# Attention row sums of the second query chunk taken from an fp16 high/low split, with the sum, normalise and output steps moved later in the iteration

A Trainium2 kernel in raw Bass, reviewed for correctness before it was run.

## The reference

~~~python
import numpy as np
import jax
import jax.numpy as jnp
def _softmax(x, axis=-1):
    return jax.nn.softmax(x, axis=axis)
def _gelu(x):
    return jax.nn.gelu(x, approximate=True)
def _silu(x):
    return jax.nn.silu(x)
def _sigmoid(x):
    return jax.nn.sigmoid(x)
def _layernorm(x, axis=-1, eps=1e-05):
    m = jnp.mean(x, axis=axis, keepdims=True)
    v = jnp.var(x, axis=axis, keepdims=True)
    return (x - m) / jnp.sqrt(v + eps)
def _scatter_add(tgt, idx, src, axis=0):
    return tgt.at[idx].add(src)
def _segment_sum(src, seg, n):
    return jax.ops.segment_sum(src, seg, n)
kernel_name = 'mk_hybrid_d1_jaxref_r8_d46229'
def setup_inputs(seed: int=0):
    np.random.seed(seed)
    _w = jnp.asarray
    def _L0_attn_a_setup():
        import jax, jax.numpy as jnp
        import numpy as np
        D = 128
        H = 16
        HD = 64
        AHD = H * HD
        B = 4
        S = 128
        EPS = 1e-05
        SMAX = float(D) ** 0.5
        def _ln(x, s, b):
            mu = jnp.mean(x, axis=-1, keepdims=True)
            var = jnp.mean(jnp.square(x - mu), axis=-1, keepdims=True)
            return (x - mu) * jax.lax.rsqrt(var + EPS) * s + b
        def _forward(x, lnq_s, lnq_b, Wq, bq, lnk_s, lnk_b, Wk, bk, lnv_s, lnv_b, Wv, bv, Wo, bo, lnm_s, lnm_b, W1, b1, W2, b2):
            Bq, Sq, _ = x.shape
            q = (_ln(x, lnq_s, lnq_b) @ Wq + bq).reshape(Bq, Sq, H, HD).transpose(0, 2, 1, 3)
            k = (_ln(x, lnk_s, lnk_b) @ Wk + bk).reshape(Bq, Sq, H, HD).transpose(0, 2, 1, 3)
            v = (_ln(x, lnv_s, lnv_b) @ Wv + bv).reshape(Bq, Sq, H, HD).transpose(0, 2, 1, 3)
            scores = jnp.einsum('bhqd,bhkd->bhqk', q, k) / SMAX
            mask = jnp.triu(jnp.full((Sq, Sq), -999.0, dtype=scores.dtype), k=Sq - 1)
            p = jax.nn.softmax(scores + mask, axis=-1)
            att = jnp.einsum('bhqk,bhkd->bhqd', p, v).transpose(0, 2, 1, 3).reshape(Bq, Sq, AHD)
            h = att @ Wo + bo + x
            y = _ln(h, lnm_s, lnm_b)
            m = jax.nn.gelu(y @ W1 + b1) @ W2 + b2
            return m + h
        key = jax.random.key(seed)
        ks = jax.random.split(key, 7)
        def lin(k, fan_in, fan_out):
            lim = 1.0 / np.sqrt(fan_in)
            kw, kb = jax.random.split(k)
            W = jax.random.uniform(kw, (fan_in, fan_out), minval=-lim, maxval=lim, dtype=jnp.float32)
            b = jax.random.uniform(kb, (fan_out,), minval=-lim, maxval=lim, dtype=jnp.float32)
            return (W, b)
        Wq, bq = lin(ks[0], D, AHD)
        Wk, bk = lin(ks[1], D, AHD)
        Wv, bv = lin(ks[2], D, AHD)
        Wo, bo = lin(ks[3], AHD, D)
        W1, b1 = lin(ks[4], D, 2 * D)
        W2, b2 = lin(ks[5], 2 * D, D)
        x = jax.random.normal(ks[6], (B, S, D), dtype=jnp.float32)
        ones = jnp.ones((D,), jnp.float32)
        zeros = jnp.zeros((D,), jnp.float32)
        return {'x': x, 'lnq_s': ones, 'lnq_b': zeros, 'Wq': Wq, 'bq': bq, 'lnk_s': ones, 'lnk_b': zeros, 'Wk': Wk, 'bk': bk, 'lnv_s': ones, 'lnv_b': zeros, 'Wv': Wv, 'bv': bv, 'Wo': Wo, 'bo': bo, 'lnm_s': ones, 'lnm_b': zeros, 'W1': W1, 'b1': b1, 'W2': W2, 'b2': b2}
    _L0_attn_a_in = _L0_attn_a_setup()
    def _L0_attn_b_setup():
        import jax, jax.numpy as jnp
        import numpy as np
        B, T, D = (4, 256, 128)
        H, Dh = (16, 64)
        key = jax.random.key(seed)
        ks = jax.random.split(key, 5)
        std_qkv = float(np.sqrt(2.0 / (Dh * D)))
        std_o = float(np.sqrt(2.0 / (D * Dh)))
        return {'x': jax.random.normal(ks[0], (B, T, D), dtype=jnp.float32), 'W_Q': jax.random.normal(ks[1], (H, Dh, D), dtype=jnp.float32) * std_qkv, 'b_Q': jnp.zeros((H, Dh), dtype=jnp.float32), 'W_K': jax.random.normal(ks[2], (H, Dh, D), dtype=jnp.float32) * std_qkv, 'b_K': jnp.zeros((H, Dh), dtype=jnp.float32), 'W_V': jax.random.normal(ks[3], (H, Dh, D), dtype=jnp.float32) * std_qkv, 'b_V': jnp.zeros((H, Dh), dtype=jnp.float32), 'W_O': jax.random.normal(ks[4], (H, D, Dh), dtype=jnp.float32) * std_o, 'b_O': jnp.zeros((D,), dtype=jnp.float32)}
    _L0_attn_b_in = _L0_attn_b_setup()
    def _L0_ffn_setup():
        import jax, jax.numpy as jnp
        import numpy as np
        B, S, DIM = (4, 256, 128)
        E, K, HID = (8, 2, 512)
        key = jax.random.key(seed)
        ks = jax.random.split(key, 8)
        init = lambda k, sh: jax.random.normal(k, sh, jnp.float32) * 0.02
        return {'x': jax.random.normal(ks[0], (B, S, DIM), jnp.float32), 'gate_w': init(ks[1], (DIM, E)), 'gate_b': jnp.zeros((E,), jnp.float32), 'w1': init(ks[2], (E, DIM, HID)), 'b1': jnp.zeros((E, HID), jnp.float32), 'w2': init(ks[3], (E, HID, DIM)), 'b2': jnp.zeros((E, DIM), jnp.float32), 'ws1': init(ks[4], (DIM, HID)), 'bs1': jnp.zeros((HID,), jnp.float32), 'ws2': init(ks[5], (HID, DIM)), 'bs2': jnp.zeros((DIM,), jnp.float32)}
    _L0_ffn_in = _L0_ffn_setup()
    _d = {'L0_attn_a_x': _L0_attn_a_in['x'], 'L0_attn_a_lnq_s': _L0_attn_a_in['lnq_s'], 'L0_attn_a_lnq_b': _L0_attn_a_in['lnq_b'], 'L0_attn_a_Wq': _L0_attn_a_in['Wq'], 'L0_attn_a_bq': _L0_attn_a_in['bq'], 'L0_attn_a_lnk_s': _L0_attn_a_in['lnk_s'], 'L0_attn_a_lnk_b': _L0_attn_a_in['lnk_b'], 'L0_attn_a_Wk': _L0_attn_a_in['Wk'], 'L0_attn_a_bk': _L0_attn_a_in['bk'], 'L0_attn_a_lnv_s': _L0_attn_a_in['lnv_s'], 'L0_attn_a_lnv_b': _L0_attn_a_in['lnv_b'], 'L0_attn_a_Wv': _L0_attn_a_in['Wv'], 'L0_attn_a_bv': _L0_attn_a_in['bv'], 'L0_attn_a_Wo': _L0_attn_a_in['Wo'], 'L0_attn_a_bo': _L0_attn_a_in['bo'], 'L0_attn_a_lnm_s': _L0_attn_a_in['lnm_s'], 'L0_attn_a_lnm_b': _L0_attn_a_in['lnm_b'], 'L0_attn_a_W1': _L0_attn_a_in['W1'], 'L0_attn_a_b1': _L0_attn_a_in['b1'], 'L0_attn_a_W2': _L0_attn_a_in['W2'], 'L0_attn_a_b2': _L0_attn_a_in['b2'], 'L0_attn_b_W_Q': _L0_attn_b_in['W_Q'], 'L0_attn_b_b_Q': _L0_attn_b_in['b_Q'], 'L0_attn_b_W_K': _L0_attn_b_in['W_K'], 'L0_attn_b_b_K': _L0_attn_b_in['b_K'], 'L0_attn_b_W_V': _L0_attn_b_in['W_V'], 'L0_attn_b_b_V': _L0_attn_b_in['b_V'], 'L0_attn_b_W_O': _L0_attn_b_in['W_O'], 'L0_attn_b_b_O': _L0_attn_b_in['b_O'], 'L0_ffn_gate_w': _L0_ffn_in['gate_w'], 'L0_ffn_gate_b': _L0_ffn_in['gate_b'], 'L0_ffn_w1': _L0_ffn_in['w1'], 'L0_ffn_b1': _L0_ffn_in['b1'], 'L0_ffn_w2': _L0_ffn_in['w2'], 'L0_ffn_b2': _L0_ffn_in['b2'], 'L0_ffn_ws1': _L0_ffn_in['ws1'], 'L0_ffn_bs1': _L0_ffn_in['bs1'], 'L0_ffn_ws2': _L0_ffn_in['ws2'], 'L0_ffn_bs2': _L0_ffn_in['bs2']}
    _x0 = _d['L0_attn_a_x']
    _d['L0_attn_a_x'] = jax.random.normal(jax.random.fold_in(jax.random.key(seed), 1), (2, 1024, 128), dtype=_x0.dtype)
    del _x0
    return _d
def reference(L0_attn_a_x, L0_attn_a_lnq_s, L0_attn_a_lnq_b, L0_attn_a_Wq, L0_attn_a_bq, L0_attn_a_lnk_s, L0_attn_a_lnk_b, L0_attn_a_Wk, L0_attn_a_bk, L0_attn_a_lnv_s, L0_attn_a_lnv_b, L0_attn_a_Wv, L0_attn_a_bv, L0_attn_a_Wo, L0_attn_a_bo, L0_attn_a_lnm_s, L0_attn_a_lnm_b, L0_attn_a_W1, L0_attn_a_b1, L0_attn_a_W2, L0_attn_a_b2, L0_attn_b_W_Q, L0_attn_b_b_Q, L0_attn_b_W_K, L0_attn_b_b_K, L0_attn_b_W_V, L0_attn_b_b_V, L0_attn_b_W_O, L0_attn_b_b_O, L0_ffn_gate_w, L0_ffn_gate_b, L0_ffn_w1, L0_ffn_b1, L0_ffn_w2, L0_ffn_b2, L0_ffn_ws1, L0_ffn_bs1, L0_ffn_ws2, L0_ffn_bs2):
    def _L0_attn_a_ref(x, lnq_s, lnq_b, Wq, bq, lnk_s, lnk_b, Wk, bk, lnv_s, lnv_b, Wv, bv, Wo, bo, lnm_s, lnm_b, W1, b1, W2, b2):
        import jax, jax.numpy as jnp
        import numpy as np
        D = 128
        H = 16
        HD = 64
        AHD = H * HD
        B = 4
        S = 128
        EPS = 1e-05
        SMAX = float(D) ** 0.5
        def _ln(x, s, b):
            mu = jnp.mean(x, axis=-1, keepdims=True)
            var = jnp.mean(jnp.square(x - mu), axis=-1, keepdims=True)
            return (x - mu) * jax.lax.rsqrt(var + EPS) * s + b
        def _forward(x, lnq_s, lnq_b, Wq, bq, lnk_s, lnk_b, Wk, bk, lnv_s, lnv_b, Wv, bv, Wo, bo, lnm_s, lnm_b, W1, b1, W2, b2):
            Bq, Sq, _ = x.shape
            q = (_ln(x, lnq_s, lnq_b) @ Wq + bq).reshape(Bq, Sq, H, HD).transpose(0, 2, 1, 3)
            k = (_ln(x, lnk_s, lnk_b) @ Wk + bk).reshape(Bq, Sq, H, HD).transpose(0, 2, 1, 3)
            v = (_ln(x, lnv_s, lnv_b) @ Wv + bv).reshape(Bq, Sq, H, HD).transpose(0, 2, 1, 3)
            scores = jnp.einsum('bhqd,bhkd->bhqk', q, k) / SMAX
            mask = jnp.triu(jnp.full((Sq, Sq), -999.0, dtype=scores.dtype), k=Sq - 1)
            p = jax.nn.softmax(scores + mask, axis=-1)
            att = jnp.einsum('bhqk,bhkd->bhqd', p, v).transpose(0, 2, 1, 3).reshape(Bq, Sq, AHD)
            h = att @ Wo + bo + x
            y = _ln(h, lnm_s, lnm_b)
            m = jax.nn.gelu(y @ W1 + b1) @ W2 + b2
            return m + h
        return _forward(x, lnq_s, lnq_b, Wq, bq, lnk_s, lnk_b, Wk, bk, lnv_s, lnv_b, Wv, bv, Wo, bo, lnm_s, lnm_b, W1, b1, W2, b2)
    def _L0_attn_b_ref(x, W_Q, b_Q, W_K, b_K, W_V, b_V, W_O, b_O):
        import jax, jax.numpy as jnp
        import numpy as np
        B, T, D = (4, 256, 128)
        H, Dh = (16, 64)
        Q = jnp.einsum('btd,hkd->bthk', x, W_Q) + b_Q
        K = jnp.einsum('btd,hkd->bthk', x, W_K) + b_K
        V = jnp.einsum('btd,hkd->bthk', x, W_V) + b_V
        d_head = W_Q.shape[1]
        scores = jnp.einsum('bqhk,bshk->bhqs', Q, K) / jnp.sqrt(jnp.asarray(d_head, x.dtype))
        attn = jax.nn.softmax(scores, axis=-1)
        out_h = jnp.einsum('bhqs,bshk->bqhk', attn, V)
        return jnp.einsum('bqhk,hdk->bqd', out_h, W_O) + b_O
    def _L0_ffn_ref(x, gate_w, gate_b, w1, b1, w2, b2, ws1, bs1, ws2, bs2):
        import jax, jax.numpy as jnp
        import numpy as np
        B, S, DIM = (4, 256, 128)
        E, K, HID = (8, 2, 512)
        orig_shape = x.shape
        xf = x.reshape(-1, DIM)
        logits = xf @ gate_w + gate_b
        top_w, top_i = jax.lax.top_k(logits, K)
        gw = jax.nn.softmax(top_w, axis=-1).astype(xf.dtype)
        combine = (gw[:, :, None] * jax.nn.one_hot(top_i, E, dtype=xf.dtype)).sum(axis=1)
        out = jnp.zeros_like(xf)
        for e in range(E):
            h = jax.nn.gelu(xf @ w1[e] + b1[e], approximate=False)
            out = out + combine[:, e:e + 1] * (h @ w2[e] + b2[e])
        shared = jax.nn.gelu(xf @ ws1 + bs1, approximate=False) @ ws2 + bs2
        return (out + shared).reshape(orig_shape)
    x = L0_attn_a_x
    x = x + _L0_attn_a_ref(_layernorm(x, axis=-1), L0_attn_a_lnq_s, L0_attn_a_lnq_b, L0_attn_a_Wq, L0_attn_a_bq, L0_attn_a_lnk_s, L0_attn_a_lnk_b, L0_attn_a_Wk, L0_attn_a_bk, L0_attn_a_lnv_s, L0_attn_a_lnv_b, L0_attn_a_Wv, L0_attn_a_bv, L0_attn_a_Wo, L0_attn_a_bo, L0_attn_a_lnm_s, L0_attn_a_lnm_b, L0_attn_a_W1, L0_attn_a_b1, L0_attn_a_W2, L0_attn_a_b2)
    x = x + _L0_ffn_ref(_layernorm(x, axis=-1), L0_ffn_gate_w, L0_ffn_gate_b, L0_ffn_w1, L0_ffn_b1, L0_ffn_w2, L0_ffn_b2, L0_ffn_ws1, L0_ffn_bs1, L0_ffn_ws2, L0_ffn_bs2)
    x = x + _L0_attn_b_ref(_layernorm(x, axis=-1), L0_attn_b_W_Q, L0_attn_b_b_Q, L0_attn_b_W_K, L0_attn_b_b_K, L0_attn_b_W_V, L0_attn_b_b_V, L0_attn_b_W_O, L0_attn_b_b_O)
    x = x + _L0_ffn_ref(_layernorm(x, axis=-1), L0_ffn_gate_w, L0_ffn_gate_b, L0_ffn_w1, L0_ffn_b1, L0_ffn_w2, L0_ffn_b2, L0_ffn_ws1, L0_ffn_bs1, L0_ffn_ws2, L0_ffn_bs2)
    return x
_drawn_inputs = setup_inputs
def setup_inputs(seed=0):
    import zlib
    import numpy as np
    out = dict(_drawn_inputs(seed))
    spreads = {'L0_attn_a_lnq_s': (1.0, 0.6),
     'L0_attn_a_lnq_b': (0.0, 0.8),
     'L0_attn_a_lnk_s': (1.0, 0.6),
     'L0_attn_a_lnk_b': (0.0, 0.8),
     'L0_attn_a_lnv_s': (1.0, 0.6),
     'L0_attn_a_lnv_b': (0.0, 0.498),
     'L0_attn_a_lnm_s': (1.0, 0.6),
     'L0_attn_a_lnm_b': (0.0, 0.646),
     'L0_attn_b_b_Q': (0.0, 0.8),
     'L0_attn_b_b_K': (0.0, 0.8),
     'L0_attn_b_b_V': (0.0, 0.299),
     'L0_attn_b_b_O': (0.0, 0.1),
     'L0_ffn_gate_b': (0.0, 0.1),
     'L0_ffn_b1': (0.0, 0.477),
     'L0_ffn_b2': (0.0, 0.1),
     'L0_ffn_bs1': (0.0, 0.361),
     'L0_ffn_bs2': (0.0, 0.1)}
    factors = {'L0_attn_a_Wq': 8.0,
     'L0_attn_a_bq': 8.0,
     'L0_attn_a_Wk': 8.0,
     'L0_attn_a_bk': 8.0,
     'L0_attn_a_Wv': 3.158,
     'L0_attn_a_bv': 3.048,
     'L0_attn_a_bo': 5.11,
     'L0_attn_a_b1': 5.677,
     'L0_attn_a_b2': 2.918,
     'L0_attn_b_W_Q': 8.0,
     'L0_attn_b_W_K': 8.0,
     'L0_attn_b_W_V': 8.0}
    for name, (base, spread) in spreads.items():
        noise = np.random.default_rng([zlib.crc32(name.encode()), seed]).standard_normal(out[name].shape)
        drawn = base * np.exp(spread * noise) if base else spread * noise
        out[name] = jnp.asarray(drawn.astype(out[name].dtype))
    for name, factor in factors.items():
        out[name] = (out[name] * factor).astype(out[name].dtype)
    return out
~~~

## The kernel before

This version passed the check below.

Parts that the change does not touch are left out, as marked.

~~~python
from contextlib import ExitStack
import concourse.bass as bass
from concourse import mybir
F32 = mybir.dt.float32
F16 = mybir.dt.float16
U32 = mybir.dt.uint32
ALU = mybir.AluOpType
ACT = mybir.ActivationFunctionType
AX = mybir.AxisListType
P = 128
B, S, D = 2, 1024, 128
TOK = B * S
NT = TOK // P
NG = TOK // 512
H, HD = 16, 64
PAIRS = H // 2
NIT = PAIRS * B
KT = S // P
NC = S // 512
U = NC * KT
E, HID = 8, 512
NE = E + 1
HT = HID // P
WS = 64.0
EPS = 1e-5
MASK = -999.0
SCALE_A = float(D) ** -0.5
SCALE_B = float(HD) ** -0.5
QB, KB, KA, QA = range(4)
QH, KL, KH, QL = range(4)
NM = KT * 2
AHEAD = 11
M_STEPS = {3: 1, 4: 1, 5: 1, 6: 2, 7: 1, 8: 2, 9: 1, 10: 1, 11: 1, 12: 1, 13: 2, 14: 1, 15: 1}
M_STEPS_FIRST = {7: 1, 8: 2, 9: 2, 10: 2, 11: 2, 12: 2, 13: 2, 14: 2, 15: 1}
def extras(u, first, last):
    out = []
    lead = 4 if first else 0
    if first and u < 4:
        out += [("N", i) for i in ((AHEAD,), (AHEAD + 1,), (AHEAD + 2,), (AHEAD + 3, AHEAD + 4))[u]]
    if not last:
        if u == lead:
            out.append(("Q", 0))
        if u == lead + 1:
            out.append(("K", 0))
        if u == lead + 2:
            out.append(("V", 0))
    if not first:
        if u == 2:
            out.append(("L", 1))
        if u == 7:
            out.append(("Y", 1))
    if u == (5 if first else 3):
        out.append(("T", 1))
    if u == 10:
        out.append(("L", 0))
    if not last:
        steps = M_STEPS_FIRST if first else M_STEPS
        done = sum(n for v, n in steps.items() if v < u)
        out += [("M", done + i) for i in range(steps.get(u, 0))]
        if u == (13 if first else 10):
            out.append(("T", 0))
    if 2 <= u < 6 and not first:
        out.append(("R", 4 + u - 2))
    if 10 <= u < 14:
        out.append(("R", u - 10))
    if u == U - 1:
        out.append(("Y", 0))
    return out
PROLOGUE = [("Q", 0), ("K", 0)] + [("M", i) for i in range(NM // 2)] + [("T", 0), ("V", 0)] + \
    [("M", i) for i in range(NM // 2, AHEAD)]
def ring_of(first, last):
    return [x for u in range(U) for x in extras(u, first, last) if x[0] not in "LR"]
PRO = len(PROLOGUE)
R0 = len(ring_of(True, False))
R1 = len(ring_of(False, False))
def at(n, value):
    return isinstance(n, int) and n == value
def ring_base(n, first):
    return PRO if first else n * R1 + (PRO + R0 - R1)
def build(nc, t, out):
    with ExitStack() as ctx:
        def sb(name, shape, dt):
            return ctx.enter_context(nc.sbuf_tensor(name, shape, dt))
        def sem(name):
            return ctx.enter_context(nc.semaphore(name))
        ps = ctx.enter_context(nc.psum_tensor("ps", [P, 8, 512], F32))
        x = sb("x", [P, NT, D], F32)
        xn = sb("xn", [P, NT, D], F32)
        xs = [sb(f"xs{v}", [P, 2, TOK], F16) for v in range(3)]
        xT32 = xs[1][:].rearrange("p a n -> p (a n)").bitcast(F32)
        wh = sb("wh", [P, 3, H * HD], F16)
        wl = sb("wl", [P, 3, H * HD], F16)
        wo = sb("wo", [P, PAIRS, D], F32)
        bqk = sb("bqk", [P, 2, PAIRS], F32)
# ... lines 95 to 100 left out
        stage = sb("stage", [P, 3, 2 * HID], F32)
        fb2s = stage[0:2, 0, :].bitcast(F16)[:, 0:NE * D]
        fb1 = sb("fb1", [P, NE, HT], F32)
        gw = sb("gw", [P, E], F32)
        gwh = sb("gwh", [P, E], F16)
        gwl = sb("gwl", [P, E], F16)
        gb = sb("gb", [P, E], F32)
        ln_sb = sb("ln_sb", [P, 4, 2], F32)
        mw1 = sb("mw1", [P, 2 * D], F32)
        mw2 = sb("mw2", [P, 2, D], F32)
        mb1 = sb("mb1", [P, 2], F32)
        mb2 = sb("mb2", [P, D], F32)
        ident = sb("ident", [P, P], F32)
        ident16 = sb("ident16", [P, P], F16)
        ones = sb("ones", [P, P], F32)
        ones16 = sb("ones16", [P, P], F16)
        mfirst = sb("mfirst", [1, P], F16)
        iota = sb("iota", [P, E], F32)
        pair = sb("pair", [P, 4, S], F16)
        heads = [sb(f"heads{b}", [P, 2, 4, S], F16) for b in range(2)]
        vb = [sb(f"vb{b}", [P, KT, P], F32) for b in range(2)]
        pt = sb("pt", [P, 4, 2, 512], F32)
        acc = sb("acc", [P, NC, 2, 512], F32)
        f = sb("f", [P, 2, S], F32)
        ou = sb("ou", [P, NC, 512], F32)
        att = sb("att", [P, NC, 512], F32)
        mxp = sb("mxp", [P, KT, 2, 2], F32)
        mtmp = sb("mtmp", [P, NC, 4, 2], F32)
        mneg = sb("mneg", [P, NC, 2, 4], F16)
        mrow = sb("mrow", [8, NC, P], F16)
        spare = sb("spare", [P, 4], F32)
        now_b1 = sb("now_b1", [P, HT], F32)
        st = sb("st", [P, NT, 6], F32)
        mv = sb("mv", [P, NT, 2], F32)
        var = sb("var", [P, NT], F32)
        std = sb("std", [P, NT], F32)
        rstd = sb("rstd", [P, NT], F32)
        var2 = sb("var2", [P, NT], F32)
        std2 = sb("std2", [P, NT], F32)
        rstd2 = sb("rstd2", [P, NT], F32)
        ix8 = sb("ix8", [P, NT, 8], U32)
        ixf = sb("ixf", [P, NT, 2], F32)
# ... lines 143 to 181 left out
        class Norm:
            STEPS = 14
            def __init__(self, name, src, dst, before, twice=None):
                self.src, self.dst, self.before, self.twice = src, dst, before, twice
                self.stats = sem(name + "_norm_stats")
# ... lines 187 to 196 left out
            def dve_stats(self, e, g):
# ... lines 198 to 204 left out
                r = slice(4 * g, 4 * g + 4)
                nc.vector.tensor_scalar(var[:, r], mv[:, r, 1], EPS, None, ALU.add).then_inc(self.stats, 1)
            def act_root(self, e, g):
                e.wait_ge(self.stats, 9 * g + 9)
                nc.scalar.activation(std[:, 4 * g:4 * g + 4], var[:, 4 * g:4 * g + 4], ACT.Sqrt).then_inc(self.root, 1)
            def dve_norm(self, e, g):
# ... lines 211 to 213 left out
                for i in range(4 * g, 4 * g + 4):
                    nc.vector.tensor_scalar(self.dst[:, i, :], self.src[:, i, :], mv[:, i, 0:1], rstd[:, i:i + 1],
                                            ALU.subtract, ALU.mult).then_inc(self.done, 1)
            def dve_stats2(self, e, g):
                r = slice(4 * g, 4 * g + 4)
# ... lines 219 to 221 left out
                e.wait_ge(self.var2, 3 * g + 2)
                nc.vector.tensor_scalar(var2[:, r], var2[:, r], EPS, None, ALU.add).then_inc(self.var2, 1)
            def act_root2(self, e, g):
                e.wait_ge(self.var2, 3 * g + 3)
# ... lines 226 to 234 left out
        class Turn:
            def __init__(self, name, norm, variants, banks, free=None, scratch=(), uses=range(4)):
                self.norm, self.variants, self.banks = norm, variants, banks
                self.free = free or {}
# ... lines 239 to 246 left out
            def number(self, g, v):
                return (g // 2) * 2 * self.n + 2 * v + g % 2
            def ready(self, g, v=-1):
                return (self.lo if self.split else self.f32), self.number(g, v % self.n) + 1
            def out32(self, g, v):
# ... lines 252 to 276 left out
            def dve(self, e, g, v=0):
# ... lines 278 to 281 left out
                e.wait_ge(self.f32, q + 1)
                nc.vector.tensor_tensor(lo, self.out32(g, v), hi, ALU.subtract).then_inc(self.lo, 1)
        class Attention:
            def __init__(self, name, scale, masked, xq, xk, xv, y, turn, w_sem, wo_sem, rows, last_bank):
# ... lines 286 to 293 left out
                self.wsplit_lo = s("w_low")
                self.y_init = s("y_init")
                self.ring_full = s("ring_full")
                self.f_ready = s("f_ready")
                self.hi_ready = s("hi_ready")
                self.lo_ready = s("lo_ready")
                self.v_ready = s("v_ready")
                self.max_ready = s("max_ready")
                self.mtmp_ready = s("mtmp_ready")
                self.mneg_ready = s("mneg_ready")
                self.mrow_ready = s("mrow_ready")
                self.assembled = s("assembled")
                self.max_rows = [s(f"max_rows{c}") for c in range(NC)]
                self.scores = s("scores")
                self.probs = s("probs")
                self.pv = s("pv")
                self.summed = s("summed")
                self.o_copied = s("o_copied")
                self.sums = s("sums")
                self.rec_ready = s("rec_ready")
                self.att_ready = s("att_ready")
                self.y_added = s("y_added")
            def freed(self, use, n):
                kind, i = use
                if kind == "Q" or kind == "K":
                    return self.f_ready, 2 * (n + 1) + (1 if kind == "Q" else 2)
                if kind == "V":
                    return self.v_ready, n + 2
                if kind == "M":
                    return self.max_ready, NM * (n + 1) + i + 1
                if kind == "N":
                    return self.max_ready, NM * n + i + 1
                if kind == "T":
                    return self.mrow_ready, (2 * (n + 1) + 1 if i == 0 else 2 * n + 2)
                if kind == "Y":
                    return self.y_added, (2 * n + 1 if i == 0 else 2 * n)
                raise ValueError(kind)
            def slot(self, number, parity):
                k = 2 * ((number + parity) % 2)
                return ps[:, k:k + 2, :]
            def pe(self, e):
                uses = PROLOGUE
                for k, use in enumerate(uses):
                    if use[0] in "QKV":
                        v = "QKV".index(use[0])
                        e.wait_ge(*self.turn.ready(1, min(v, self.turn.n - 1)))
                        e.wait_ge(self.wsplit_lo, v + 1)
                    if k >= 2:
                        e.wait_ge(*self.freed(uses[k - 2], -1))
                    self.pe_use(e, use, -1, 0, 1, k)
                    if use == ("M", 1):
# ... lines 345 to 347 left out
                if self.masked:
                    e.wait_ge(loads["mask"], 16 * B)
                e.wait_ge(self.turn.f32, self.turn.number(2, self.turn.n - 1) + 1)
                self.pe_iteration(e, 0, 0, 0, True, False)
                with e.Fori(0, NIT // 2 - 1) as j:
                    self.pe_iteration(e, 2 * j + 1, j, 1, False, False)
                    self.pe_iteration(e, 2 * j + 2, j + 1, 0, False, False)
                self.pe_iteration(e, NIT - 1, PAIRS - 1, 1, False, True)
                self.pe_pv(e, NIT - 1, 1, U - 1)
            def pe_last_sums(self, e):
                self.pe_sums(e, NIT, 1)
            def pe_last_y(self, e):
                self.pe_y(e, NIT, 1, self.last_y, PAIRS - 1)
            def pe_iteration(self, e, n, p, b, first, last):
                uses = ring_of(first, last)
                before = PROLOGUE if first else ring_of(at(n, 1), False)
                chain = [(x, n - 1 if not first else -1) for x in before[-2:]] + [(x, n) for x in uses]
                k = 0
                for u in range(U):
                    c, kt = divmod(u, KT)
                    if u == 0:
                        e.wait_ge(self.assembled, 96 * (n + 1))
                        e.wait_ge(self.max_rows[0], 32 * (n + 1))
                    if kt == 0 and c == 1:
                        e.wait_ge(self.max_rows[1], 32 * (n + 1))
                    for h in range(2):
                        if not (first and u == 0):
                            e.wait_ge(self.probs, 2 * U * n + 2 * u + h - 1)
                        self.pe_scores(e, b, h, c, kt)
                    multiplied = False
                    for use in extras(u, first, last) + [None]:
                        if use is None or use == ("Y", 0):
                            if not multiplied:
                                if u > 0:
                                    self.pe_pv(e, n, b, u - 1)
                                elif not first:
                                    self.pe_pv(e, n - 1, 1 - b, U - 1)
                                multiplied = True
                            if use is None:
                                continue
                        if use[0] == "L":
                            self.pe_sums(e, n, use[1])
                        if use[0] in "LR":
                            continue
                        if first and use == ("Q", 0):
                            e.wait_ge(*self.turn.ready(3))
                        e.wait_ge(*self.freed(*chain[k]))
                        self.pe_use(e, use, n, p, b, k)
                        k += 1
            def pe_use(self, e, use, n, p, b, k):
                kind, i = use
                slot = self.ring_slot(n, b, k)
                p1, b1 = p + b if not at(n, -1) else 0, 1 - b
                if kind in "QK":
                    self.pe_qk(e, "QK".index(kind), p1, b1, slot)
                elif kind == "V":
                    self.pe_v(e, p1, b1, slot)
                elif kind in "MN":
                    e.wait_ge(self.hi_ready, 2 * n + (4 if kind == "M" else 2))
                    self.pe_m(i, slot)
                elif kind == "T":
                    e.wait_ge(self.mneg_ready, 2 * (n + 1) + 1 if i == 0 else 2 * n + 2)
                    nc.tensor.transpose(slot[0:8, 0, 0:64].bitcast(F16),
                                        mneg[:, i].rearrange("p h t -> p (h t)"), ident16[:]).then_inc(self.ring_full, 1)
                elif kind == "Y":
                    self.pe_y(e, n, i, slot, p if i == 0 else p + b - 1)
            def ring_slot(self, n, b, k):
# ... lines 415 to 449 left out
            def pe_scores(self, e, b, h, c, kt):
                hb = heads[b]
                keys, queries = slice(P * kt, P * kt + P), slice(512 * c, 512 * c + 512)
                o = ps[:, 4 + h, :]
                rows = HD + 3 if self.masked else HD + 1
                nc.tensor.matmul(o, hb[:, h, KA, keys], hb[:, h, QA, queries], start=True, stop=False)
                last = nc.tensor.matmul(o, hb[0:rows, h, KB, keys], hb[0:rows, h, QB, queries],
                                        start=False, stop=True)
                last.then_inc(self.scores, 1)
            def pe_pv(self, e, n, b, u):
                c, kt = divmod(u, KT)
                e.wait_ge(self.probs, 2 * U * n + 2 * u + 2)
                if u == 0:
                    e.wait_ge(self.v_ready, n + 1)
                if kt == 0 and not (at(n, 0) and c == 0):
                    e.wait_ge(self.o_copied, 2 * n + c)
                for h in range(2):
                    last = nc.tensor.matmul(ps[HD * h:HD * h + HD, 6, :], vb[b][:, kt, HD * h:HD * h + HD], pt[:, u % 4, h, :],
                                            start=(kt == 0), stop=(kt == KT - 1), skip_group_check=True)
                last.then_inc(self.pv, 1)
            def pe_sums(self, e, n, i):
                chunk = 2 * n if i == 0 else 2 * n - 1
                e.wait_ge(self.summed, 7 * chunk + 7)
                if not (at(n, 0) and i == 0):
                    e.wait_ge(self.rec_ready, 4 * chunk)
                for h in range(2):
                    last = nc.tensor.matmul(ps[HD * h:HD * h + HD, 7, :], ones[:, 0:HD], acc[:, i, h, :],
                                            start=True, stop=True, skip_group_check=True)
                last.then_inc(self.sums, 1)
            def pe_y(self, e, n, i, slot, p):
                e.wait_ge(self.att_ready, 2 * n + 1 if i == 0 else 2 * n)
                for k in range(4):
                    last = nc.tensor.matmul(slot[:, 0, P * k:P * k + P], att[:, i, P * k:P * k + P],
                                            wo[:, p, :] if isinstance(p, int) else wo[:, bass.ds(p, 1), :].rearrange("p a n -> p (a n)"),
                                            start=True, stop=True)
                last.then_inc(self.ring_full, 1)
            def act_prologue(self, e):
                for k, use in enumerate(PROLOGUE):
                    self.act_use(e, use, -1, 0, 1, k, k)
                    if ("act", use) in self.between:
                        self.between["act", use](e)
            def act(self, e):
                self.act_prologue(e)
                e.wait_ge(self.lo_ready, 2)
                for v in range(self.turn.n):
                    for g in (2, 3):
                        self.turn.act(e, g, v)
                self.act_iteration(e, 0, 0, 0, True, False)
                with e.Fori(0, NIT // 2 - 1) as j:
                    self.act_iteration(e, 2 * j + 1, j, 1, False, False)
                    self.act_iteration(e, 2 * j + 2, j + 1, 0, False, False)
                self.act_iteration(e, NIT - 1, PAIRS - 1, 1, False, True)
                self.act_copy_o(e, NIT - 1, 1)
            def act_weights(self, e, which=range(3)):
                e.wait_ge(self.w_sem, 16 * 5)
                for i in which:
                    nc.scalar.activation(wh[:, i, :], self.raw_weights(i), ACT.Copy, scale=WS).then_inc(self.wsplit_hi, 1)
            def act_iteration(self, e, n, p, b, first, last):
                k, base = 0, ring_base(n, first)
                for u in range(U):
                    self.act_exp(e, n, u, first)
                    for use in extras(u, first, last):
                        if use[0] not in "LR":
                            self.act_use(e, use, n, p, b, k, base + k)
                            k += 1
                    if u == 0 and not first:
                        self.act_copy_o(e, n - 1, 1)
                    if u == KT:
                        self.act_copy_o(e, n, 0)
                    if last and ("act", u) in self.beside:
                        self.beside["act", u](e)
            def act_exp(self, e, n, u, first):
                if not (first and u < 4):
                    e.wait_ge(self.pv, U * n + u - 3)
                    if u >= 4:
                        c, kt = divmod(u - 4, KT)
                        e.wait_ge(self.summed, 14 * n + 7 * c + max(kt, 1))
                    else:
                        e.wait_ge(self.summed, 14 * n - 14 + 7 + U // 2 - 4 + u)
                for h in range(2):
                    e.wait_ge(self.scores, 2 * U * n + 2 * u + h + 1)
                    nc.scalar.activation(pt[:, u % 4, h, :], ps[:, 4 + h, :], ACT.Exp,
                                         scale=self.scale).then_inc(self.probs, 1)
            def act_use(self, e, use, n, p, b, k, number):
                kind, _ = use
                if kind not in "QK":
                    return
                slot = self.ring_slot(n, b, k)
                which = "QK".index(kind)
                p1 = p + b if not at(n, -1) else 0
# ... lines 540 to 552 left out
            def act_copy_o(self, e, n, c):
# ... lines 554 to 556 left out
                elif not at(n, 0):
                    e.wait_ge(self.att_ready, 2 * n - 1)
                nc.scalar.activation(ou[:, c, :], ps[:, 6, :], ACT.Copy).then_inc(self.o_copied, 1)
            def dve_weights(self, e, which=range(3)):
                for i in which:
                    e.wait_ge(self.wsplit_hi, i + 1)
                    nc.vector.scalar_tensor_tensor(out=wl[:, i, :], in0=self.raw_weights(i), scalar=WS, in1=wh[:, i, :],
                                                   op0=ALU.mult, op1=ALU.subtract).then_inc(self.wsplit_lo, 1)
            def dve(self, e):
                for k, use in enumerate(PROLOGUE):
                    self.dve_use(e, use, -1, 0, 1, k, k)
                    if ("dve", use) in self.between:
                        self.between["dve", use](e)
                for v in range(self.turn.n):
                    for g in (2, 3):
                        self.turn.dve(e, g, v)
                e.wait_ge(self.wo_sem, 32)
                y = self.y
                nc.vector.tensor_tensor(y[:], y[:], bo[:].rearrange("p (a n) -> p a n", a=1).broadcast_to([P, NT, D]),
                                        ALU.add).then_inc(self.y_init, 1)
                self.dve_iteration(e, 0, 0, 0, True, False)
                with e.Fori(0, NIT // 2 - 1) as j:
                    self.dve_iteration(e, 2 * j + 1, j, 1, False, False)
                    self.dve_iteration(e, 2 * j + 2, j + 1, 0, False, False)
                self.dve_iteration(e, NIT - 1, PAIRS - 1, 1, False, True)
            def dve_last_normalise(self, e):
                for piece in range(4):
                    self.dve_normalise(e, NIT, 1, piece)
            def dve_last_y(self, e):
                self.dve_add_y(e, NIT, 1, 1, self.last_y, NIT * R1 + (PRO + R0 - R1) - self.ahead + 1)
            ahead = R1 - len(ring_of(False, True))
            def raw_weights(self, i):
                return (acc[:, 0].rearrange("p h n -> p (h n)"), acc[:, 1].rearrange("p h n -> p (h n)"),
                        ou[:].rearrange("p c n -> p (c n)"))[i]
            def dve_iteration(self, e, n, p, b, first, last):
                k, base = 0, ring_base(n, first)
                for u in range(U):
                    for use in extras(u, first, last):
                        if use[0] == "L":
                            continue
                        if use[0] == "R":
                            self.dve_normalise(e, n, *divmod(use[1], 4))
                            continue
                        self.dve_use(e, use, n, p, b, k, base + k)
                        k += 1
                    if last and ("dve", u) in self.beside:
                        self.beside["dve", u](e)
            def dve_use(self, e, use, n, p, b, k, number):
                kind, i = use
                slot = self.ring_slot(n, b, k)
                if kind in "QK":
                    which = "QK".index(kind)
                    done = 2 * (n + 1) + which + 1
                    hi, lo = (pair[:, s, :] for s in ((QH, QL), (KH, KL))[which])
                    e.wait_ge(self.f_ready, done)
                    nc.vector.tensor_tensor(lo, f[:, which, :], hi, ALU.subtract).then_inc(self.lo_ready, 1)
                    return
                e.wait_ge(self.ring_full, number + 1)
# ... lines 615 to 623 left out
                elif kind in "MN":
                    m = n + 1 if kind == "M" else n
                    t_, half = divmod(i, 2)
                    nc.vector.tensor_reduce(mxp[:, t_, :, half], slot, AX.X, ALU.max).then_inc(self.max_ready, 1)
                    if t_ % 4 == 3 and half == 1:
                        c = t_ // 4
# ... lines 630 to 635 left out
                elif kind == "T":
                    m = n + 1 if i == 0 else n
                    if not (at(m, 0)):
                        e.wait_ge(self.max_rows[i], 32 * m)
                    nc.vector.tensor_copy(mrow[:, i, :], slot[0:8, 0, 0:64].bitcast(F16)).then_inc(self.mrow_ready, 1)
                elif kind == "Y":
                    self.dve_add_y(e, n, i, b if i == 0 else 1 - b, slot, None)
            def dve_normalise(self, e, n, i, piece):
                chunk = 2 * n if i == 0 else 2 * n - 1
                if piece == 0:
                    e.wait_ge(self.sums, chunk + 1)
                cols = slice(P * piece, P * piece + P)
                nc.vector.reciprocal(att[:, i, cols], ps[:, 7, cols]).then_inc(self.rec_ready, 1)
                if piece == 3:
                    e.wait_ge(self.rec_ready, 4 * chunk + 4)
                    e.wait_ge(self.o_copied, chunk + 1)
                    nc.vector.tensor_tensor(att[:, i, :], ou[:, i, :], att[:, i, :], ALU.mult).then_inc(self.att_ready, 1)
            def dve_add_y(self, e, n, i, b, slot, full):
# ... lines 654 to 664 left out
            Y_DONE = 2 * NIT
# ... lines 666 to 670 left out
            def pool_iteration(self, e, n):
                for c in range(NC):
                    if not at(n, 0):
                        e.wait_ge(self.sums, 2 * (n - 1) + c + 1)
                    for kt in range(1, KT):
                        u = KT * c + kt
                        e.wait_ge(self.probs, 2 * U * n + 2 * u + 2)
                        one = pt[:, (u - 1) % 4] if kt == 1 else acc[:, c]
                        if kt > 1:
                            e.wait_ge(self.summed, 14 * n + 7 * c + kt - 1)
                        nc.gpsimd.tensor_tensor(acc[:, c], one, pt[:, u % 4], ALU.add).then_inc(self.summed, 1)
            def sp(self, e):
                self.sp_assemble(e, 0, 0)
# ... lines 684 to 707 left out
        class Mlp:
            def __init__(self, turn, attn):
                self.turn, self.attn = turn, attn
                self.up = sem("mlp_up")
# ... lines 712 to 716 left out
            def pe_up(self, e, g):
                if g == 0:
                    e.wait_ge(loads["mlp"], 16 * 4)
                e.wait_ge(self.turn.f32, g + 1)
                for i in range(2):
                    k = 2 * g + i
                    if k == 0:
                        e.wait_ge(self.attn.probs, 2 * U * NIT)
                    elif k == 1:
                        e.wait_ge(self.attn.o_copied, 2 * NIT)
                    else:
                        e.wait_ge(self.gelu, k - 1)
# ... lines 729 to 748 left out
            def dve_h(self, e, g):
                e.wait_ge(self.x_b2, 1)
                e.wait_ge(self.attn.y_added, 2 * NIT - 3 + g)
                xg = x[:, 4 * g:4 * g + 4, :]
                nc.vector.tensor_tensor(xg, xg, xn[:, 4 * g:4 * g + 4, :], ALU.add).then_inc(self.x_h, 1)
# ... lines 754 to 759 left out
        class Moe:
            def __init__(self, name, turn):
                self.turn = turn
                def s(what):
# ... lines 764 to 775 left out
            NK = NE * NG
            G_LG, G_MAX = 1, 1 + NT
            G_IDX = 1 + 2 * NT
            G_D = G_IDX + 2
            G_END = G_D + 9
# ... lines 781 to 789 left out
            def pe(self, e, after):
                self.pe_down(e, 0, 2)
                e.wait_ge(*self.turn.ready(NG - 1))
                self.pe_gate(e)
                self.pe_up(e, 0, 3, False)
# ... lines 795 to 807 left out
            def pe_up(self, e, ex, c, start):
                for i in range(HT):
# ... lines 810 to 817 left out
                    nc.tensor.matmul(ps[:, i, :], hi, xs[0][:, 1, cols], start=False, stop=False)
                    nc.tensor.matmul(ps[:, i, :], lo, xs[0][:, 0, cols], start=False, stop=True).then_inc(self.up, 1)
            def pe_down(self, e, ex, c):
                k = 4 * ex + c
# ... lines 822 to 902 left out
            def dve_gate(self, e):
# ... lines 904 to 916 left out
                nc.vector.tensor_copy(ixf[:], ix8[:, :, 0:2]).then_inc(g, 1)
                nc.vector.tensor_tensor(gd[:], mx8[:, :, 1], mx8[:, :, 0], ALU.subtract).then_inc(g, 1)
            def dve_gate_weights(self, e):
                g = self.gate
                e.wait_ge(self.gexp, 1)
                n = self.G_D
                nc.vector.tensor_scalar(gden[:], ge[:], 1.0, None, ALU.add).then_inc(g, 1)
                e.wait_ge(g, n + 1)
                nc.vector.reciprocal(g1[:], gden[:]).then_inc(g, 1)
# ... lines 926 to 937 left out
                e.wait_ge(g, n + 8)
                nc.vector.tensor_scalar(combs[:], comb[:], 1.0 / WS, None, ALU.mult).then_inc(g, 1)
                e.wait_ge(g, self.G_END)
            def dve_expert(self, e, ex):
# ... lines 942 to 944 left out
            def dve_split(self, e, ex, c, start):
# ... lines 946 to 948 left out
                for i in range(HT):
# ... lines 950 to 954 left out
                    else:
                        nc.vector.tensor_copy(hs[:, 0, i, :], src).then_inc(self.hi, 1)
                        e.wait_ge(self.hi, n)
                    nc.vector.tensor_tensor(hs[:, 1, i, :], src, hs[:, 0, i, :], ALU.subtract).then_inc(self.lo, 1)
            def dve_combine(self, e, ex, c):
                k = 4 * ex + c
# ... lines 961 to 1006 left out
        def act_expert_weights(e, ex):
            e.wait_ge(staged[ex % 3], 32 * (ex // 3 + 1))
            nc.scalar.activation(w1h[:, ex, :], stage[:, ex % 3, 0:HID], ACT.Copy, scale=WS).then_inc(w_hi, 1)
            nc.scalar.activation(w2h[:, ex, :], stage[:, ex % 3, HID:2 * HID], ACT.Copy, scale=WS).then_inc(w_hi, 1)
        def dve_expert_weights(e, ex):
            for i, (hi, lo) in enumerate(((w1h, w1l), (w2h, w2l))):
                e.wait_ge(w_hi, 2 * ex + i + 1)
                nc.vector.scalar_tensor_tensor(out=lo[:, ex, :], in0=stage[:, ex % 3, HID * i:HID * i + HID], scalar=WS,
                                               in1=hi[:, ex, :], op0=ALU.mult, op1=ALU.subtract).then_inc(w_lo, 1)
        def act_small_weights(e):
            e.wait_ge(loads["gate"], 16 * 2)
            e.wait_ge(loads["ffn"], 16 * 3)
            nc.scalar.activation(gwh[:], gw[:], ACT.Copy, scale=WS).then_inc(small_hi, 1)
            nc.scalar.activation(fb2h, fb2, ACT.Copy, scale=WS).then_inc(small_hi, 1)
        def dve_small_weights(e):
            e.wait_ge(small_hi, 2)
            nc.vector.scalar_tensor_tensor(out=gwl[:], in0=gw[:], scalar=WS, in1=gwh[:], op0=ALU.mult, op1=ALU.subtract)\
                .then_inc(small_lo, 1)
            nc.vector.tensor_scalar(fb2h, fb2h, ident[0:2, 1:2], None, ALU.mult).then_inc(small_hi, 1)
            e.wait_ge(small_hi, 3)
            nc.vector.scalar_tensor_tensor(out=fb2s, in0=fb2, scalar=WS, in1=fb2h, op0=ALU.mult, op1=ALU.subtract)\
                .then_inc(small_lo, 1)
        WEIGHT_STEP = {0: 0, 1: 1, 2: 2, 7: 3, 8: 4, 9: 5, 12: 6, 13: 7, 14: 8}
# ... lines 1030 to 1053 left out
        def _(sp):
# ... lines 1055 to 1061 left out
            for b in range(B):
                sp.dma_start(heads[b][HD + 1:HD + 3, :, QB:KB + 1, :], t["mrows"]).then_inc(loads["mask"], 16)
            for ex in range(3):
                load_expert(sp, ex)
# ... lines 1066 to 1087 left out
        def _(pool):
            nc.gpsimd.memset(ones[:], 1.0).then_inc(const_ready, 1)
            pool.wait_ge(const_ready, 1)
            nc.gpsimd.memset(spare[:], 0.0).then_inc(const_ready, 1)
            pool.wait_ge(const_ready, 2)
            nc.gpsimd.memset(ones16[:], 1.0).then_inc(const_ready, 1)
            pool.wait_ge(const_ready, 3)
            for b in range(B):
                nc.gpsimd.memset(heads[b][HD:HD + 1, :, KB, :], 1.0).then_inc(rows_ready, 1)
                pool.wait_ge(rows_ready, b + 1)
            attn_a.pool(pool)
            pool.wait_ge(moe1.down, Moe.NK)
            for b in range(B):
                nc.gpsimd.memset(heads[b][HD:HD + 1, :, KB, :], 1.0).then_inc(rows_ready, 1)
                pool.wait_ge(rows_ready, B + b + 1)
            attn_b.pool(pool)
        @block.scalar
        def _(act):
# ... lines 1106 to 1155 left out
            norm_f2.act_root(act, 2)
            act.wait_ge(attn_b.summed, 14 * NIT - 2)
            moe2.act_offsets(act, 0)
            moe2.act_chunk(act, 0, 0)
            turn_f2.act(act, 2)
            act.wait_ge(attn_b.summed, 14 * NIT)
            moe2.act_chunk(act, 0, 1)
            norm_f2.act_root(act, 3)
# ... lines 1164 to 1245 left out
        def _(pe):
# ... lines 1247 to 1286 left out
            pe.wait_ge(turn_f2.lo, 1)
            pe.wait_ge(attn_b.y_added, 2 * NIT - 1)
            moe2.pe_up(pe, 0, 0, True)
            attn_b.pe_last_sums(pe)
# ... lines 1291 to 1300 left out
def kernel(**inputs):
# ... lines 1302 to 1315 left out
    arrays = {
        "x": a["attn_a_x"],
        "ident": np.eye(128, dtype=np.float32), "ident16": np.eye(128, dtype=np.float16),
        "mrows": mrows, "mfirst": first, "iota": np.tile(np.arange(E, dtype=np.float32), (128, 1)),
# ... lines 1320 to 1335 left out
    for name, v in arrays.items():
        v = np.ascontiguousarray(v)
        feeds[f"in_{name}"] = v
        aps[name] = nc.dram_tensor(f"in_{name}", v.shape, _mybir.dt.from_np(v.dtype), kind="ExternalInput").ap()
    out = nc.dram_tensor("out_0", (B, S, D), _mybir.dt.float32, kind="ExternalOutput").ap()
# ... lines 1341 to 1344 left out
~~~

## The change

The softmax denominators of the second 512-query chunk came from fp32 matmuls of `ones` with `acc`, which are slow on the tensor engine. Here ScalarE rounds `acc[:, 1]` to fp16, VectorE forms the remainder, and the tensor engine adds both halves into bank 7 with fp16 matmuls against `ones16`. New schedule entries H and S place the two split steps at u = 2 and 3. The sum, the normalise pieces and the Y product of that chunk move two steps later, and the multiply-and-Y ordering in `pe_iteration` is rewritten more simply through `pe_extra`.

~~~diff
--- before.py
+++ after.py
@@ -45,10 +45,14 @@
         if u == lead + 2:
             out.append(("V", 0))
     if not first:
         if u == 2:
+            out.append(("H", 1))
+        if u == 3:
+            out.append(("S", 1))
+        if u == 4:
             out.append(("L", 1))
-        if u == 7:
+        if u == 9:
             out.append(("Y", 1))
     if u == (5 if first else 3):
         out.append(("T", 1))
     if u == 10:
@@ -58,19 +62,19 @@
         done = sum(n for v, n in steps.items() if v < u)
         out += [("M", done + i) for i in range(steps.get(u, 0))]
         if u == (13 if first else 10):
             out.append(("T", 0))
-    if 2 <= u < 6 and not first:
-        out.append(("R", 4 + u - 2))
+    if 4 <= u < 8 and not first:
+        out.append(("R", 4 + u - 4))
     if 10 <= u < 14:
         out.append(("R", u - 10))
     if u == U - 1:
         out.append(("Y", 0))
     return out
 PROLOGUE = [("Q", 0), ("K", 0)] + [("M", i) for i in range(NM // 2)] + [("T", 0), ("V", 0)] + \
     [("M", i) for i in range(NM // 2, AHEAD)]
 def ring_of(first, last):
-    return [x for u in range(U) for x in extras(u, first, last) if x[0] not in "LR"]
+    return [x for u in range(U) for x in extras(u, first, last) if x[0] not in "HSLR"]
 PRO = len(PROLOGUE)
 R0 = len(ring_of(True, False))
 R1 = len(ring_of(False, False))
 def at(n, value):
@@ -120,8 +124,9 @@
         heads = [sb(f"heads{b}", [P, 2, 4, S], F16) for b in range(2)]
         vb = [sb(f"vb{b}", [P, KT, P], F32) for b in range(2)]
         pt = sb("pt", [P, 4, 2, 512], F32)
         acc = sb("acc", [P, NC, 2, 512], F32)
+        accs = sb("accs", [P, 2, 2, 512], F16)
         f = sb("f", [P, 2, S], F32)
         ou = sb("ou", [P, NC, 512], F32)
         att = sb("att", [P, NC, 512], F32)
         mxp = sb("mxp", [P, KT, 2, 2], F32)
@@ -308,8 +313,10 @@
                 self.probs = s("probs")
                 self.pv = s("pv")
                 self.summed = s("summed")
                 self.o_copied = s("o_copied")
+                self.acc_hi = s("acc_high")
+                self.acc_lo = s("acc_low")
                 self.sums = s("sums")
                 self.rec_ready = s("rec_ready")
                 self.att_ready = s("att_ready")
                 self.y_added = s("y_added")
@@ -373,28 +380,28 @@
                     for h in range(2):
                         if not (first and u == 0):
                             e.wait_ge(self.probs, 2 * U * n + 2 * u + h - 1)
                         self.pe_scores(e, b, h, c, kt)
-                    multiplied = False
-                    for use in extras(u, first, last) + [None]:
-                        if use is None or use == ("Y", 0):
-                            if not multiplied:
-                                if u > 0:
-                                    self.pe_pv(e, n, b, u - 1)
-                                elif not first:
-                                    self.pe_pv(e, n - 1, 1 - b, U - 1)
-                                multiplied = True
-                            if use is None:
-                                continue
-                        if use[0] == "L":
-                            self.pe_sums(e, n, use[1])
-                        if use[0] in "LR":
-                            continue
-                        if first and use == ("Q", 0):
-                            e.wait_ge(*self.turn.ready(3))
-                        e.wait_ge(*self.freed(*chain[k]))
-                        self.pe_use(e, use, n, p, b, k)
-                        k += 1
+                    uses_now = extras(u, first, last)
+                    for use in uses_now:
+                        if use != ("Y", 0):
+                            k = self.pe_extra(e, use, n, p, b, k, chain, first)
+                    if u > 0:
+                        self.pe_pv(e, n, b, u - 1)
+                    elif not first:
+                        self.pe_pv(e, n - 1, 1 - b, U - 1)
+                    if ("Y", 0) in uses_now:
+                        k = self.pe_extra(e, ("Y", 0), n, p, b, k, chain, first)
+            def pe_extra(self, e, use, n, p, b, k, chain, first):
+                if use[0] == "L":
+                    self.pe_sums(e, n, use[1])
+                if use[0] in "HSLR":
+                    return k
+                if first and use == ("Q", 0):
+                    e.wait_ge(*self.turn.ready(3))
+                e.wait_ge(*self.freed(*chain[k]))
+                self.pe_use(e, use, n, p, b, k)
+                return k + 1
             def pe_use(self, e, use, n, p, b, k):
                 kind, i = use
                 slot = self.ring_slot(n, b, k)
                 p1, b1 = p + b if not at(n, -1) else 0, 1 - b
@@ -468,14 +475,23 @@
                                             start=(kt == 0), stop=(kt == KT - 1), skip_group_check=True)
                 last.then_inc(self.pv, 1)
             def pe_sums(self, e, n, i):
                 chunk = 2 * n if i == 0 else 2 * n - 1
-                e.wait_ge(self.summed, 7 * chunk + 7)
+                if i == 0:
+                    e.wait_ge(self.summed, 7 * chunk + 7)
+                else:
+                    e.wait_ge(self.acc_lo, n)
                 if not (at(n, 0) and i == 0):
                     e.wait_ge(self.rec_ready, 4 * chunk)
-                for h in range(2):
-                    last = nc.tensor.matmul(ps[HD * h:HD * h + HD, 7, :], ones[:, 0:HD], acc[:, i, h, :],
-                                            start=True, stop=True, skip_group_check=True)
+                if i == 0:
+                    for h in range(2):
+                        last = nc.tensor.matmul(ps[HD * h:HD * h + HD, 7, :], ones[:, 0:HD], acc[:, i, h, :],
+                                                start=True, stop=True, skip_group_check=True)
+                else:
+                    for half in range(2):
+                        for h in range(2):
+                            last = nc.tensor.matmul(ps[HD * h:HD * h + HD, 7, :], ones16[:, 0:HD], accs[:, half, h, :],
+                                                    start=(half == 0), stop=(half == 1), skip_group_check=True)
                 last.then_inc(self.sums, 1)
             def pe_y(self, e, n, i, slot, p):
                 e.wait_ge(self.att_ready, 2 * n + 1 if i == 0 else 2 * n)
                 for k in range(4):
@@ -499,8 +515,9 @@
                     self.act_iteration(e, 2 * j + 1, j, 1, False, False)
                     self.act_iteration(e, 2 * j + 2, j + 1, 0, False, False)
                 self.act_iteration(e, NIT - 1, PAIRS - 1, 1, False, True)
                 self.act_copy_o(e, NIT - 1, 1)
+                self.act_split_sums(e, NIT)
             def act_weights(self, e, which=range(3)):
                 e.wait_ge(self.w_sem, 16 * 5)
                 for i in which:
                     nc.scalar.activation(wh[:, i, :], self.raw_weights(i), ACT.Copy, scale=WS).then_inc(self.wsplit_hi, 1)
@@ -508,17 +525,23 @@
                 k, base = 0, ring_base(n, first)
                 for u in range(U):
                     self.act_exp(e, n, u, first)
                     for use in extras(u, first, last):
-                        if use[0] not in "LR":
+                        if use[0] == "H":
+                            self.act_split_sums(e, n)
+                        if use[0] not in "HSLR":
                             self.act_use(e, use, n, p, b, k, base + k)
                             k += 1
                     if u == 0 and not first:
                         self.act_copy_o(e, n - 1, 1)
                     if u == KT:
                         self.act_copy_o(e, n, 0)
                     if last and ("act", u) in self.beside:
                         self.beside["act", u](e)
+            def act_split_sums(self, e, n):
+                e.wait_ge(self.summed, 14 * n)
+                e.wait_ge(self.sums, 2 * n - 1)
+                nc.scalar.activation(accs[:, 0], acc[:, 1], ACT.Copy).then_inc(self.acc_hi, 1)
             def act_exp(self, e, n, u, first):
                 if not (first and u < 4):
                     e.wait_ge(self.pv, U * n + u - 3)
                     if u >= 4:
@@ -578,9 +601,13 @@
                 with e.Fori(0, NIT // 2 - 1) as j:
                     self.dve_iteration(e, 2 * j + 1, j, 1, False, False)
                     self.dve_iteration(e, 2 * j + 2, j + 1, 0, False, False)
                 self.dve_iteration(e, NIT - 1, PAIRS - 1, 1, False, True)
+            def dve_split_sums(self, e, n):
+                e.wait_ge(self.acc_hi, n)
+                nc.vector.tensor_tensor(accs[:, 1], acc[:, 1], accs[:, 0], ALU.subtract).then_inc(self.acc_lo, 1)
             def dve_last_normalise(self, e):
+                self.dve_split_sums(e, NIT)
                 for piece in range(4):
                     self.dve_normalise(e, NIT, 1, piece)
             def dve_last_y(self, e):
                 self.dve_add_y(e, NIT, 1, 1, self.last_y, NIT * R1 + (PRO + R0 - R1) - self.ahead + 1)
@@ -591,9 +618,11 @@
             def dve_iteration(self, e, n, p, b, first, last):
                 k, base = 0, ring_base(n, first)
                 for u in range(U):
                     for use in extras(u, first, last):
-                        if use[0] == "L":
+                        if use[0] == "S":
+                            self.dve_split_sums(e, n)
+                        if use[0] in "HSL":
                             continue
                         if use[0] == "R":
                             self.dve_normalise(e, n, *divmod(use[1], 4))
                             continue
~~~

## The check

The check is the build for the chip, then a run in the instruction-level simulator with its race detector on. The run must end, and the outputs must be finite and agree with the reference within bounds. The ways it can end:

A. it passes
B. a data race: two accesses to the same memory (SBUF, PSUM or DRAM) that nothing orders, a PSUM bank conflict among them
C. a semaphore race: a wait that different increments can meet, or an increment or clear that is not ordered with a wait and can change what the wait sees
D. deadlock or hang: instructions wait on each other for ever, whether the build finds the cycle, the simulator stops, or the run times out
E. NaN or inf turns up in an output or on the way
F. wrong values: finite, but they differ from the reference by more than the check allows
G. a read of memory that was never written or still holds another tile's data, or an access out of bounds
H. the build refuses the kernel: no space, an operand or instruction that the hardware rules do not allow, or a check of the builder such as low-precision accumulation
I. the chip stops the program with an error

## The review, before the run

**`acc[:, 1]`.** Pool writes it as `summed` 14n-6 to 14n in iteration n-1. ACT reads it after `wait_ge(self.summed, 14 * n)`. DVE reads it after `acc_hi >= n`, which inherits that order. Pool overwrites it in iteration n only after `sums >= 2(n-1)+1+1 = 2n`. That value comes from the L1 matmuls, which follow `acc_lo >= n`, so both readers are done. Safe.

**`accs`, single-buffered.** The previous PE read ends at `sums = 2n-2`. ACT waits for `2n-1`, which is stronger, and DVE's write follows ACT's increment. PE reads after `acc_lo`, which covers both halves. Across the two attentions, ACT first writes at n = 1 behind `attn_b.sums >= 1`, after all of attn_a's PE work. Safe.

**Counts.** `acc_hi` and `acc_lo` rise once per n = 1..NIT: 15 times in the iterations and once in the tail, for NIT = 16. `sums` is 2n-1 after L0 of iteration n-1 and 2n after L1 of iteration n. The tail waits for 31, which L0 of the last iteration supplies.

**Bank 7.** L1 still waits for `rec_ready >= 4(2n-1)`, so chunk 2n-2 has been fully read. The order is start h0, start h1, accumulate h0, accumulate h1. The heads write partitions 0–63 and 64–127. By the Trainium skill's PSUM page, a start clears only the quadrants it writes, so h1's start does not disturb h0. `sums` rides on the last matmul.

**`ones16`.** Pool's memset completes (`const_ready` 3) before any `summed` increment, and PE waits on `summed` for L0 first. Ordered.

**Order in the loop.**
- ACT's H at u = 2 needs `summed` 14n, the same value its exp at u = 3 already required.
- DVE's S at u = 3 needs only that H.
- PE's L1 at u = 4 needs S, and DVE's R4 at u = 4 needs L1. PE issues L1 before its M at u = 4, and DVE takes M before R4. No cycle.
- R ends at u = 7 and Y1 follows at u = 9, the same gap as before.
- Pool's second chunk starts at u = 9 and needs L1 from u = 4.

**Ring.** H and S are filtered on PE, ACT, DVE and in `ring_of`. R1 stays 23 and R0 stays 27, so slot parity and `ring_base` hold. The chain is rebuilt from `ring_of`, which walks `extras` as every engine's loop does, so Y1's new place is seen by every engine. `pe_extra` issues the same order, because Y0 was always last at u = 15.

**Numerics.** Exponentials are taken after subtracting a near-exact row maximum, so `acc` is at most about 8 to 10, far from fp16 overflow. High plus low keeps about 22 bits. Subnormal loss is negligible against a denominator near 1.

**Least trusted: the last iteration and the tails.** The `beside` hooks are not shown. If a DVE hook at u = 7 or 8 waits for `y_added >= 2*NIT - 2`, DVE would wait on its own Y1, now at u = 9. Also, `pe_last_sums` now needs DVE to have reached `dve_last_normalise`. Any DVE step before that call which needs PE work issued after `pe_last_sums` would close a cycle. In the tail that is visible, PE issues `moe2.pe_up(pe, 0, 0, True)` before the sums. ACT's split comes before `norm_f2.act_root(act, 2)` and needs neither that root nor later DVE work. Nothing visible closes a loop.

**Space.** `accs` adds 4096 bytes per partition. The visible tensors, with four 9216-byte expert weight tensors and `bo`, come to about 204,000 bytes before it, against about 212,800 usable. That leaves roughly 4,700 bytes afterwards for the hidden gate buffers and any V bias. It is tight.

Chances: A 62%, B 3%, C 2%, D 16%, E 1%, F 3%, G 1%, H 11%, I 1%.

Forecast: A

## The result

The version passed the check.

## Which parts matter

Each of these was run through the same check:

- the change without its part at lines 472 to 503 (from `e.wait_ge(self.summed, 7 * chunk + 7)`) of the kernel before: deadlocked ("DeadlockException: Deadlock detected! / simulate(): machine quiescent with 40 timeline(s) still parked — deadlock: /   core 0 I-11017: parked on DeviceAcquire { device: Engine { engine: Activation, component: WAIT_STAGE }, role: OTHER, parts: DeviceParts { mask: 65535, mode: 0 } }")

## Why

**Which run decides.** The full change passed. Removing the part at lines 472 to 503 deadlocked. That part holds the new `pe_sums` body and, counted from the hunk headers, the ACT tail call `self.act_split_sums(e, NIT)` inserted after line 502.

Counting explains the hang. ACT raises `acc_hi` once in each iteration n = 1 to 15, at H, and in the full version a 16th time in its tail, after `self.act_copy_o(e, NIT - 1, 1)`. DVE waits once in each of the same iterations, and later in its own tail `dve_last_normalise` calls `self.dve_split_sums(e, NIT)`, which waits for `acc_hi` 16. With the ACT tail call gone the value stops at 15. DVE is the waiter; the missing holder is an increment that ACT, past its last iteration, never issues. The tool names an Activation timeline among 40 parked ones. That fits engines stopped behind DVE, but it does not say which wait came first.

**`acc[:, 1]`.** Pool must not overwrite it while ACT and DVE split it. Pool waits for `sums >= 2n` before the second chunk of iteration n. That value is raised by L1, and L1 now waits on `e.wait_ge(self.acc_lo, n)`. DVE raises `acc_lo` after its own read, and DVE had waited on `acc_hi`, so both reads are covered. Had `pe_sums` kept only the `summed` wait, `sums` would no longer vouch for those reads, and their order would have to come from other waits. The removed part contains this too.

**`accs`.** There is one buffer. ACT rewrites it after `e.wait_ge(self.sums, 2 * n - 1)`, while L1 of the previous iteration raised `sums` to 2n-2 after reading it. The wait for `summed` 14n already implies this order: Pool's second chunk of iteration n-1 waits for `sums` 2n-2 before it raises `summed` to 14n. By these lines the `sums` wait repeats an order that is already there (not run without it).

**Bank 7.** The first half starts and the second accumulates: `start=(half == 0), stop=(half == 1)`. Heads write partitions 0–63 and 64–127. The Trainium skill's PSUM page says a start clears the written bits only over the bank and the 32-partition quadrants written, so head 1's start leaves head 0's alone. Starting only head 0 would let head 1 add to an old sum (not run).

**Engine order.** ACT's H at u = 2 waits for `summed` 14n, which its exp at u = 3 needed anyway: 14n - 14 + 7 + 8 - 4 + 3 = 14n. DVE's S is at u = 3, PE's L1 at u = 4, and the R pieces run from u = 4 to 7, before L0 at u = 10 reuses bank 7. Placing L1 after a PE step that needs a later DVE use could close a cycle (not run).

**Ring.** `"HSLR"` is filtered in `ring_of`, `pe_extra` and ACT; DVE skips `"HSL"` and handles R itself. R1 stays 23 and R0 stays 27. Counting H or S on one engine only would shift that engine's slot numbers (not run).

**Not settled.** The removed part joins two edits, so the run does not separate them. The other edits have no run of their own: the move of Y1 to u = 9, the later R pieces and `pe_extra`. The `beside` hooks, the wait lines of `act_copy_o` and the full allocation are left out above; only the pass speaks for them.

## On a chip

The two interleaved head groups in bank 7 rest on the quadrant rule of the Trainium skill's PSUM page, which was measured on trn2, so that part has support beyond the simulator. No chip run is shown. Neither the fp16 split's accuracy on silicon nor whether the fp16 sums save time is shown by anything above.

## The review in hindsight

The forecast was right. The step that the deadlocked run bears on is the count: "`acc_hi` and `acc_lo` rise once per n = 1..NIT: 15 times in the iterations and once in the tail, for NIT = 16." The deadlocked run lacks that tail increment, so the count is the line the run bears out.

The order argument for `acc[:, 1]` through `sums >= 2n` and `acc_lo` was also closed by quoted waits, and the quadrant argument for bank 7 by a stated rule. The two largest doubts, D at 16% and H at 11%, lay in the `beside` hooks, the tails and the allocation. Those lines are largely left out, and the pass settles them.

One thing could have been sharper. The review named the tails as least trusted but asked only whether a cycle could form there. It did not say that a missing ACT tail call would leave DVE at 15 against 16, although its own count already contained that.

## What to carry to other kernels

When a new handshake enters a loop whose last unit of work is finished in a tail, count the increments and waits of the loop and the tail together on each engine. Here 15 in the iterations and one in the tail matched a final wait of 16, and a run without the part holding the tail increment deadlocked. When a new reader is added to a shared buffer, follow the semaphore that allows the overwrite back to that reader, and see that the chain passes through it.
